# A change to a kernel

A Trainium2 kernel in raw Bass. Each change is traced through the code before it is run; then its result is given, and at the end why.

## The inputs

From the reference program:

~~~python
kernel_name = 'mk_seq_postln_d2_jaxref_r8_7fea7b'
~~~

The reference program's inputs, by name, type and shape:

~~~text
L0_attn_x: float32 [8, 256, 256]
L0_attn_in_proj_w: float32 [768, 256]
L0_attn_in_proj_b: float32 [768]
L0_attn_short_w: float32 [768, 1, 3]
L0_attn_short_b: float32 [768]
L0_attn_mlp_w0: float32 [64, 3]
L0_attn_mlp_b0: float32 [64]
L0_attn_sin_freq: float32 [1, 64]
L0_attn_mlp_w1: float32 [64, 64]
L0_attn_mlp_b1: float32 [64]
L0_attn_mlp_w2: float32 [64, 64]
L0_attn_mlp_b2: float32 [64]
L0_attn_mlp_w3: float32 [256, 64]
L0_attn_filter_bias: float32 [256]
L0_attn_out_proj_w: float32 [256, 256]
L0_attn_out_proj_b: float32 [256]
L0_ffn_W1: float32 [1024, 256]
L0_ffn_W2: float32 [256, 1024]
L0_ffn_W3: float32 [1024, 256]
L1_attn_Wq: float32 [256, 256]
L1_attn_Wk: float32 [256, 64]
L1_attn_Wv: float32 [256, 64]
L1_attn_Wo: float32 [256, 256]
L1_ffn_w_gate: float32 [256, 64]
L1_ffn_w_shared_up: float32 [256, 128]
L1_ffn_w_shared_down: float32 [64, 256]
L1_ffn_w_up: float32 [64, 256, 64]
L1_ffn_w_down: float32 [64, 32, 256]
~~~

## The kernel

This version passes the check below. Parts that the changes do not touch are left out, as marked.

~~~python
from contextlib import ExitStack
import concourse.bass as bass
from concourse import mybir
F32 = mybir.dt.float32
F32R = mybir.dt.float32r
BF16 = mybir.dt.bfloat16
U32 = mybir.dt.uint32
I32 = mybir.dt.int32
ALU = mybir.AluOpType
ACT = mybir.ActivationFunctionType
AX_X = mybir.AxisListType.X
P = 128
NB, L, D = 8, 256, 256
TOK = NB * L
LT = L // P
# ... lines 16 to 23 left out
E, EH, HS = 64, 32, 64
TOPK, CAP = 6, 128
EPT = P // EH
ET = E // EPT
# ... lines 28 to 41 left out
ROUNDS = 4
ROW_BANKS = (1, 3, 4, 7)
RTOK = TOK // ROUNDS
GROUPS = ET
XBUF, YBUF = 4, 3
DENSE = NB - 1
# ... lines 48 to 50 left out
def mixed_kernel(nc, x, xT, w_in, conv, mlp, w_out, b_out, w1, w3, w2, wqv, wo, wgate, ident_in, mats, decay, wexp,
                 out):
    with ExitStack() as ctx:
# ... lines 54 to 63 left out
        xtok = keep_sb("xtok", [P, NB * LT, D])
# ... lines 65 to 78 left out
        before = keep_sb("before", [P, E], BF16)
# ... lines 80 to 84 left out
        gshared = keep_sb("gshared", [HS, RTOK])
        vshared = keep_sb("vshared", [HS, RTOK])
# ... lines 87 to 90 left out
        dests_both = keep_sb("dests", [P, 2, LT, TOPK])
# ... lines 92 to 132 left out
        slot_int, own_int, dest_int = x3s[:, 0, 0:E].bitcast(I32), x3s[:, 0, E:2 * E].bitcast(I32), \
            x3s[:, 1, 0:LT * TOPK].bitcast(I32)
# ... lines 135 to 156 left out
        rs2 = sb("rs2", [P, LT, HQ + HKV])
        qpad = sb("qpad", [P, LT, G, HKV, 2, DH], F32R)
        kpad = sb("kpad", [P, LT, 2, HKV, 2, DH], F32R)
        identr = sb("identr", [P, P], F32R)
        vaug = sb("vaug", [P, LT, HKV, 32])
        QT = sb("QT", [P, G, L], F32R)
        KT = sb("KT", [P, 2, L], F32R)
        yT = sb("yT", [P, G, L])
        ynT = yT[:, 0:DT, :]
        rden = sb("rden", [P, LT, G, HKV])
        store_q = sb("store_q", [P, LT * G * P])
        sq, = views(store_q, (LT, QV))
        qn, kn = views(store_q, (LT, HQ * DH), (LT, HKV * DH))
        ytok, = views(store_q, (LT, HQ * DH))
        arg, turns, hf = lnC[0:FO, 0, :], lnC[0:FO, 1, :], lnC_in[0:FO, 0, :]
        layers_memory.close()
        def d_sb(name, shape, dt=F32):
            return keep_sb("mix_" + name, shape, dt)
        wex = d_sb("wex", [P, ET + 1, 3 * D])
        hshared = d_sb("hshared", [HS, TOK])
        gx = d_sb("gx", [P, XBUF, EPT, RW])
        gxT = d_sb("gxT", [P, 2, 2, 2 * D])
        gth = d_sb("gth", [P, 2, CAP])
        gh = d_sb("gh", [P, 2, CAP])
        gy = d_sb("gy", [P, YBUF, EPT, D])
        mine = d_sb("mine", [P, ET, EPT, TOPK])
        both = d_sb("both", [P, ET, EPT, 2, TOPK])
        gate_dest = d_sb("gate_dest", [P, ET, EPT, 2])
        where = d_sb("where", [P, ET, EPT], U32)
        parts = wex[:, 0:ET, :].rearrange("p (n t a) w -> p n t (a w)", n=4, t=LT)
        in_gx = gx.rearrange("p x e r -> p (x e r)")[:, 0:LT * TOPK * D].rearrange("p (t w) -> p t w", t=LT)
        in_gy = gy.rearrange("p y e d -> p (y e d)").rearrange("p (t w) -> p t w", t=LT)
        in_xT = x3T[:, :, 0:TOPK * D]
        back = [in_gx, in_gy, in_xT, parts[:, 0], parts[:, 1], parts[:, 2], parts[:, 3]]
        layers_end = d_sb("layers_end", [P, 320])
        dth = d_sb("dth", [P, 2, L])
        dh = d_sb("dh", [P, 2, L])
# ... lines 194 to 199 stand in the diff
        ps = ctx.enter_context(nc.psum_tensor("ps", [P, 8, 512], F32))
        bank = [ps[:, n, :] for n in range(8)]
        s_mat, s_filt, s_conv, s_u, s_wout, s_x, s_xT, s_w2l, s_wc = (sem("s_" + n) for n in (
            "mat", "filt", "conv", "u", "wout", "x", "xT", "w2l", "wc"))
        s_decay = sem("s_decay")
        s_wb = [sem("s_w1"), sem("s_w3")]
        s_zero, s_sent, s_wex = sem("s_zero"), sem("s_sent"), sem("s_wex")
        s_wexs = sem("s_wexs")
        s_gx = [sem(f"s_gx{n}") for n in range(XBUF)]
        s_gy = [sem(f"s_gy{n}") for n in range(YBUF)]
        s_back = [sem(f"s_back{n}") for n in range(DENSE)]
        s_out = [sem(f"s_out{n}") for n in range(2)]
        i_dve, i_pool, i_pe, i_act = (sem("i_" + n) for n in ("dve", "pool", "pe", "act"))
        i_w13hi, i_w13 = sem("i_w13hi"), sem("i_w13")
        i_w2 = sem("i_w2")
        i_w2pe = sem("i_w2pe")
        i_w2done = sem("i_w2done")
        i_bias2 = sem("i_bias2")
        i_zero = sem("i_zero")
        i_ids = sem("i_ids")
        i_pads = sem("i_pads")
        i_bout = sem("i_bout")
        names = """a_full a_proj a_free a_u a_conv a_vT a_vtok a_Vr a_Yr a_Yi a_yx a_ln a_x1hi a_x1T a_dve a_pool a_var
                   a_rstd a_kept a_Vi b_full b_free b_th b_g b_h b_ln b_x2T b_dve b_pool b_var b_rstd
                   b_kept c_qv c_sq c_ms c_rs c_q c_v c_qt c_qtc c_ktc c_s c_p c_pv c_y c_den c_ssum c_yn c_wo c_ss
                   c_rms c_wod c_tr c_x3 c_dve c_pool r_pool r_var r_rstd r_kept r_ln c_lg c_sc c_pick c_pos c_key
# ... lines 226 to 232 stand in the diff
                self.eng, self.s, self.per, self.n = eng, s, per, 0
            def begin(self, b):
                if self.n and self.per is None:
                    self.per = self.n
                self.b, self.n = b, 0
            def link(self, ins):
                self.n += 1
                ins.then_inc(self.s, 1)
            def settle(self):
                self.eng.wait_ge(self.s, self.n if self.per is None else self.b * self.per + self.n)
        def at(eng, name, b, k, per):
            eng.wait_ge(S[name], b * per + k)
        def ago(eng, name, b, k, per):
            if not (isinstance(b, int) and b == 0):
                eng.wait_ge(S[name], (b - 1) * per + k)
        def hold():
            nc.vector.memset(scratch[:, :], 0.0)
        def tiles(b):
            return bass.ds(b * LT, LT)
        def toks(b):
            return bass.ds(b * L, L)
        def halves(t):
            return t.rearrange("p (a n) -> p a n", a=2)
        ORDER = """R.ln1 A.u0 A.c0 B.up0 R.ln2 C.qv A.u1 A.c1 B.up1 R.tr A.u2 A.c2 R.logit B.up2 B.up3 C.q A.vT B.up4
                   B.up5 A.real C.qt A.imag S.send B.up6 C.s0 B.up7 C.s1 A.mix C.p0 C.s2 R.route B.down0 B.down1
                   A.back R.pos C.p1 R.slot A.out C.s3 C.p2 C.p3 A.ln1 A.ln2 B.down2 C.den B.down3 B.ln1 C.spread
                   B.ln2 A.tr R.copy C.out0 C.out1 C.square B.tr""".split()
        FIRST = """F.0 F.1 A.u0 A.u1 F.2 A.c0 A.c1 A.u2 F.3 F.8 A.vT F.12 A.c2 A.real F.4 F.5 A.imag A.Yr F.6 N.u0 N.u1
                   A.mix F.13 N.e0 N.c0 A.back N.e1 N.c1 F.14 A.out N.u2 A.ln1 F.15 A.ln2 F.7 A.tr N.e2""".split()
        SECOND = """F.10 A.vT B.up0 A.real B.up1 A.imag F.11 B.up2 B.up3 F.9 A.Yr B.up4 B.up5 A.mix B.up6 B.up7 A.c2
                    A.back B.down0 B.down1 A.out A.ln1 A.ln2 B.down2 B.down3 B.ln1 A.tr B.ln2 B.tr""".split()
        LAST_BUT_ONE = """R.ln1 B.up0 R.ln2 C.qv B.up1 R.tr B.up2 R.logit B.up3 S.send C.q B.up4 C.qt B.up5
                          B.up6 C.s0 C.s1 C.p0 C.s2 R.route B.up7 B.down0 B.down1 R.pos C.p1 R.slot R.copy C.s3
                          T.early C.p2 C.p3 C.den B.down2 B.down3 C.spread B.ln1 C.out0 C.out1 B.ln2 C.square
                          B.tr""".split()
        LAST = """R.ln1 C.qv R.ln2 S.rest C.nw C.q R.tr R.logit R.copy H.0 H.e0 R.route R.pos C.qt H.1 R.slot C.kt C.s0
                  H.d0 C.s1 T.send C.p0 C.s2 C.p1 K.0 C.s3 C.p2 H.e1 C.p3 H.d1 H.2 H.e2 C.den H.d2 K.1 C.spread C.out0
                  C.out1 C.square X.begin""".split()
        EXPERTS = """R.ln1 K.2 X.first R.ln2 X.1 R.tr R.logit X.2 R.route R.pos X.3 R.gates H.3""".split() + \
            [f"X.{n}" for n in range(LAG, GROUPS + LAG + 1)]
        def layers(eng, steps, after_first=None):
# ... lines 274 to 284 left out
            with eng.Fori(4, NB) as i:
                turn(i, i - 1, i - 2, i - 3, i - 4)
            turn(None, NB - 1, NB - 2, NB - 3, NB - 4, LAST_BUT_ONE)
            turn(None, None, NB - 1, NB - 2, NB - 3, LAST)
            turn(None, None, None, NB - 1, None, EXPERTS)
        def sent_before(eng, b):
            if not (isinstance(b, int) and b in (0, NB - 2)):
                eng.wait_ge(s_sent, b * 16 * LT * TOPK)
        def first_two_through(eng):
            at(eng, "a_kept", NB - 1, 1, 1)
            at(eng, "b_kept", NB - 1, 1, 1)
            at(eng, "b_x2T", NB - 1, 1, 1)
        def message_of(b):
            return (send_6, slots_6) if isinstance(b, int) and b == NB - 2 else (send, slots)
# ... lines 299 to 302 left out
        def at_last(b):
            return isinstance(b, int) and b == NB - 1
# ... lines 305 to 312 left out
        def _(sp):
# ... lines 314 to 319 left out
            sp.dma_start(xtok[:, :, :], x).then_inc(s_x, 16)
# ... lines 321 to 332 left out
            sp.dma_start(routed.rearrange("(p r) w -> p r w", p=P),
                         zero[:, 0:D].unsqueeze(1).broadcast_to([P, TOK * TOPK // P, D])).then_inc(s_zero, 16)
            first_two_through(sp)
            sp.dma_start(wex[:, ET, :], wexp[ET, :, 0:3 * D]).then_inc(s_wexs, 16)
            sp.dma_start(wex[:, 0:ET, :], wexp[0:ET, :, 0:3 * D].rearrange("j p w -> p j w")).then_inc(s_wex, 16)
            sp.wait_ge(s_sent, DENSE * 16 * LT * TOPK)
# ... lines 339 to 348 left out
            at(sp, "h_up", ROUNDS - 1, 1, 1)
            for b in range(DENSE):
                if b >= 3:
                    sp.wait_ge(S["q_dn"], 4 * (b - 2))
                rows = routed[b * L * TOPK:(b + 1) * L * TOPK, :].rearrange("(t p k) d -> p t (k d)", p=P, k=TOPK)
                sp.dma_start(back[b], rows).then_inc(s_back[b], 16)
            for n in range(2):
                sp.wait_ge(s_out[n], 16 * (NB // 2))
        @block.scalar
        def _(act):
# ... lines 359 to 376 left out
            def a_u(b, part):
# ... lines 378 to 380 left out
                for q in range(2):
                    m = 4 - 2 * part + q
                    nc.scalar.activation(u[:, m, 2:L + 2], columns[:, q, :], ACT.Identity,
                                         bias=bin_sb[:, m:m + 1])
                    last = nc.scalar.activation(uc[:, m, :], columns[:, q, :], ACT.Identity,
                                                bias=bias2[:, m:m + 1], scale=sw[:, 2, m:m + 1])
# ... lines 387 to 400 left out
            def b_th(b, h):
# ... lines 402 to 406 left out
                nc.scalar.activation(th[:, h % 2, :], bank[1 + h % 2][:, 0:L], ACT.Tanh, scale=0.5)\
# ... lines 408 to 412 left out
            def c_sq(b):
                at(act, "c_qv", b, 1, 1)
                ago(act, "c_ssum", b, 1, 1)
                for t in range(LT):
                    last = nc.scalar.activation(sq[:, t, :], bank[3 + t][:, 0:QV], ACT.Square, scale=DH ** -0.5)
# ... lines 418 to 440 left out
            def c_ss(b):
                at(act, "c_wo", b, 1, 1)
                at(act, "c_ms", b, 1, 1)
                for t in range(LT):
                    last = nc.scalar.activation(sq[:, t, 0:D], halves(bank[5])[:, t, :], ACT.Square,
                                                scale=D ** -0.5)
# ... lines 447 to 460 left out
            def c_sc(b):
                at(act, "c_lg", b, 1, 1)
                ago(act, "c_pick", b, 1, 1)
                nc.scalar.activation(rep[:, :, :], bank[5][:, 0:LT * E].rearrange("p (t e) -> p t e", t=LT),
                                     ACT.Tanh, scale=0.5).then_inc(S["c_sc"], 1)
            def h_act(r):
# ... lines 467 to 470 left out
                nc.scalar.activation(gshared[:, :], shared_bank(r)[0:HS, :], ACT.Tanh, scale=0.5).then_inc(S["h_th"], 1)
                nc.scalar.activation(vshared[:, :], shared_bank(r)[HS:2 * HS, :], ACT.Copy).then_inc(S["h_v"], 1)
            steps = {**{f"F.{k}": lambda _, k=k: f_sine(k) for k in range(3)}, "A.u0": lambda b: a_u(b, 0),
# ... lines 474 to 477 left out
                     **{f"H.e{r}": lambda _, r=r: h_act(r) for r in range(ROUNDS - 1)}, "H.3": lambda _: h_act(ROUNDS - 1),
# ... lines 479 to 490 left out
            def g_tanh(j):
# ... lines 492 to 494 left out
                nc.scalar.activation(gth[:, j % 2, :], bank[0][:, 0:CAP], ACT.Tanh, scale=0.5)\
                    .then_inc(S["g_th"], 1)
            def g_rows(j):
# ... lines 498 to 501 left out
                for i in (0, 1):
                    last = nc.scalar.activation(gy[:, j % YBUF, i, :], bank[ROW_BANKS[i]][:, 0:D], ACT.Copy,
                                                scale=gate_dest[:, j, i, 0:1])
                last.then_inc(S["g_ya"], 1)
            def q_tanh(k):
                act.wait_ge(S["q_up"], k + 1)
                if k >= 2:
                    act.wait_ge(S["q_g"], k - 1)
                nc.scalar.activation(dth[:, k % 2, :], bank[5][:, 0:L], ACT.Tanh, scale=0.5).then_inc(S["q_th"], 1)
            def q_widen(k):
                if k == 0:
                    at(act, "c_gates", 0, 1, 1)
                if k >= 2:
                    act.wait_ge(S["q_gt"], k - 1)
                nc.scalar.activation(wide[:, k % 2, :, :].rearrange("p t (e h) -> p t e h", e=EPT),
                                     kept[:, :, k * EPT:(k + 1) * EPT].unsqueeze(3).broadcast_to([P, LT, EPT, EH]),
                                     ACT.Copy).then_inc(S["q_wide"], 1)
            def x_begin():
                g_half(0, 0)
                g_half(0, 1)
            def x_step(n):
                if LAG <= n < GROUPS + LAG:
                    q_tanh(n - LAG)
                if n + 1 < GROUPS:
                    g_half(n + 1, 0)
                if n < GROUPS:
                    g_tanh(n)
                if 2 <= n <= GROUPS:
                    g_rows(n - 1)
                if n + 1 < GROUPS:
                    g_half(n + 1, 1)
                if LAG <= n < GROUPS + LAG - 1:
                    q_widen(n - LAG + 1)
            steps["R.gates"] = lambda _: q_widen(0)
            def x_first():
                g_tanh(0)
                g_half(1, 0)
                g_half(1, 1)
                g_rows(0)
            steps["X.begin"] = lambda _: x_begin()
            steps["X.first"] = lambda _: x_first()
# ... lines 543 to 548 stand in the diff
        def _(pe):
            mm, tr = nc.tensor.matmul, nc.tensor.transpose
            ident = ident_sb[:, :]
            def f_pe(k):
                if k == 0:
                    pe.wait_ge(s_filt, 16)
                    mm(bank[3][0:FO, 0:L], m0, pos_sb, start=True, stop=True).then_inc(i_pe, 1)
                elif k < 3:
                    pe.wait_ge(i_act, k)
                    mm(bank[3][0:FO, 0:L], (m1, m2)[k - 1], hf, start=True, stop=True).then_inc(i_pe, 1)
                elif k == 3:
                    pe.wait_ge(i_act, 3)
                    for t in range(LT):
                        last = mm(halves(bank[3])[:, t, :], hf[:, t * P:(t + 1) * P], m3, start=True, stop=True)
                    last.then_inc(i_pe, 1)
                else:
                    pe.wait_ge(i_dve, 20)
                    pe.wait_ge(s_mat, 32)
                    for q, (first, wide) in enumerate((("cos_t", "cos_w"), ("msin_t", "msin_w"))):
                        view = halves(bank[1 + q])
                        mm(view[:, 0, :], mat[first], taps[:, 0, :], start=True, stop=True)
                        mm(view[:, 1, :], mat[first], taps[:, 1, :], start=True, stop=False)
                        mm(view[:, 1, :], mat[wide], taps[:, 0, :], start=False, stop=True).then_inc(i_pe, 1)
            def hadamard():
                pe.wait_ge(i_w2, 6)
                at(pe, "a_u", 1, 3, 3)
                at(pe, "a_vtok", 1, 1, 1)
                for q in range(HT // 2):
                    mm(bank[4 + q][:, :], mat["had"], w2_tmp[:, 2 * q:2 * q + 2, :].rearrange("p a d -> p (a d)"),
                       start=True, stop=True).then_inc(i_w2pe, 1)
            def loaded():
                pe.wait_ge(i_w13, 4)
                pe.wait_ge(s_wc, 160)
                pe.wait_ge(s_xT, 16)
            def a_u(b, part):
                if at_first(b):
                    if part == 0:
                        pe.wait_ge(s_u, 32)
                elif at_second(b):
# ... lines 588 to 591 left out
                for q in range(2):
                    m = 4 - 2 * part + q
                    for c in range(DT):
                        last = mm(halves(a_bank(b, part))[:, q, :], win[:, c, m * P:(m + 1) * P], xT0[:, c, toks(b)],
# ... lines 596 to 603 left out
            def a_vT(b):
                if at_first(b):
                    at(pe, "a_u", 0, 1, 3)
                elif at_second(b):
# ... lines 608 to 613 left out
                for t in range(LT):
                    for m in range(DT):
                        last = tr(halves(a_bank(b, 3))[:, t, m * P:(m + 1) * P], vT[:, m, t * P:(t + 1) * P], ident)
                last.then_inc(S["a_full"], 1)
            def a_dft(b, k):
# ... lines 619 to 622 left out
                last = mm(bank[0][:, :], mat[("cos_t", "msin_t")[k]],
                          vtok[:, :, :].rearrange("p t d -> p (t d)"), start=True, stop=True)
                last.then_inc(S["a_full"], 1)
            def a_idft(b):
# ... lines 627 to 629 left out
                for m in range(DT):
                    for t in range(LT):
                        o = halves(bank[0])[:, m, t * P:(t + 1) * P]
                        mm(o, Yr[:, t, m * P:(m + 1) * P], mat["icos"], start=True, stop=False)
                        last = mm(o, Yi[:, t, m * P:(m + 1) * P], mat["imsin"], start=False, stop=True)
                last.then_inc(S["a_full"], 1)
            def a_out(b):
# ... lines 637 to 640 left out
                for t in range(LT):
                    for m in range(DT):
                        last = mm(halves(bank[0])[:, t, :], yx[:, m, t * P:(t + 1) * P], wout[:, m, :],
                                  start=m == 0, stop=m == DT - 1)
                last.then_inc(S["a_full"], 1)
            def turn_rows(dst, src, b, normed):
                for t in range(LT):
                    at(pe, normed, b, t + 1, 2)
                    for m in range(DT):
                        last = tr(halves(dst)[:, m, t * P:(t + 1) * P], src[:, t, m * P:(m + 1) * P], ident)
# ... lines 651 to 654 left out
            def b_up(b, h):
# ... lines 656 to 659 left out
                elif h == 0:
# ... lines 661 to 663 left out
                for q in range(2):
                    for n, (w, v) in enumerate(((w13hi, x1hi), (w13hi, x1lo), (w13lo, x1hi))):
                        for c in range(DT):
                            last = mm(halves(bank[1 + h % 2])[:, q, :], w[:, q, c, h * P:(h + 1) * P], v[:, c, :],
                                      start=c + n == 0, stop=c == DT - 1 and n == 2)
                last.then_inc(S["b_full"], 1)
            def b_down(b, part):
# ... lines 671 to 674 left out
                for h in hidden:
                    last = mm(halves(bank[1])[:, t, :], hT[:, h, t * P:(t + 1) * P], w2_sb[:, h, :],
# ... lines 677 to 684 left out
            def c_qv(b):
                at(pe, "b_x2T", b, 1, 1)
                ago(pe, "c_yn", b, 2, 2)
                for t in range(LT):
                    for c in range(DT):
                        last = mm(bank[3 + t][:, 0:QV], x2T[:, c, t * P:(t + 1) * P], wqv_sb[:, c, :],
                                  start=c == 0, stop=c == DT - 1)
                last.then_inc(S["c_qv"], 1)
            def c_qt(b):
                at(pe, "c_v", b, 1, 1)
                ago(pe, "c_sc", b, 1, 1)
                for t in range(LT):
                    at(pe, "c_q", b, t + 1, 2)
                    for g in range(G):
                        mm(halves(bank[5 + g // 2])[:, g % 2, t * P:(t + 1) * P],
                           qpad[:, t, g, :, :, :].rearrange("p h s d -> p (h s d)"), identr[:, :], start=True, stop=True)
                    for s in range(2):
                        last = mm(halves(bank[7])[:, s, t * P:(t + 1) * P],
# ... lines 703 to 705 left out
            def c_s(b, n):
# ... lines 707 to 712 left out
                for s in range(2):
                    for h in range(HKV):
                        r = slice(32 * h, 32 * h + 32)
                        last = mm(bank[3 + h][:, :], KT[r, s, t * P:(t + 1) * P],
# ... lines 717 to 720 left out
            def c_pv(b, n):
                if n == 2:
                    at(pe, "c_y", b, 1, 2)
                for i in range(4):
                    if i % 2 == 0:
                        at(pe, "c_p", b, 2 * n + 1 + i // 2, 8)
                    last = mm(bank[7][32 * i:32 * i + 32, :], vaug[:, n % 2, i, :], prob[n % 2][:, i, :],
                              start=n % 2 == 0, stop=n % 2 == 1, skip_group_check=True)
                last.then_inc(S["c_pv"], 1)
            def c_den(b):
                at(pe, "c_y", b, 2, 2)
                at(pe, "c_p", b, 8, 8)
                for t in range(LT):
                    for g in range(G):
                        last = tr(bank[3 + t][:, g * P:(g + 1) * P], yT[:, g, t * P:(t + 1) * P], ident)
                last.then_inc(S["c_den"], 1)
            def c_back(b):
                for t in range(LT):
                    at(pe, "c_yn", b, t + 1, 2)
                    for m in range(DT):
                        last = tr(halves(bank[6])[:, m, t * P:(t + 1) * P], ytok[:, t, m * P:(m + 1) * P], ident)
                last.then_inc(S["c_back"], 1)
            def c_wo(b, t):
                at(pe, "c_ynT", b, 1, 1)
                for m in range(DT):
                    last = mm(halves(bank[5])[:, t, :], ynT[:, m, t * P:(t + 1) * P], wo_sb[:, m, :],
# ... lines 747 to 752 left out
            def c_lg(b):
                at(pe, "c_x3", b, 1, 2)
                for t in range(LT):
                    for c in range(DT):
                        last = mm(bank[5][:, t * E:(t + 1) * E], x3s[:, c, t * P:(t + 1) * P], wg_sb[:, c, :],
                                  start=c == 0, stop=c == DT - 1)
                last.then_inc(S["c_lg"], 1)
            def c_pos(b):
                at(pe, "c_pick", b, 1, 1)
                there = bank[2]
                if isinstance(b, int) and b == DENSE:
                    there = bank[6]
                    at(pe, "k_add", ROUNDS - 2, 1, 2)
                if isinstance(b, int) and b >= NB - 2:
                    at(pe, "b_x2T", NB - 1, 1, 1)
# ... lines 768 to 773 left out
                mm(there[:, 0:E], trib[:, :], picked[:, 0, :], start=True, stop=False)
                mm(there[:, 0:E], onesb[:, :], before[:, :], start=False, stop=True)
                mm(there[:, E:2 * E], trib[:, :], picked[:, 1, :], start=True, stop=False)
                mm(there[:, E:2 * E], onesb[:, :], picked[:, 0, :], start=False, stop=False)
                mm(there[:, E:2 * E], onesb[:, :], before[:, :], start=False, stop=True).then_inc(S["c_pos"], 1)
            def h_pe(r):
# ... lines 780 to 783 left out
                if r == 2:
                    at(pe, "h_h", 0, 1, 1)
                    at(pe, "k_add", 0, 1, 2)
                elif r == 3:
                    at(pe, "c_key", DENSE, 1, 1)
                for c in range(DT):
                    last = mm(shared_bank(r)[:, :], wex[:, ET, c * P:(c + 1) * P], x3T[:, c, r * RTOK:(r + 1) * RTOK],
                              start=c == 0, stop=c == DT - 1)
                last.then_inc(S["h_up"], 1)
            def k_pe(r):
                at(pe, "h_h", r, 1, 1)
                if r == 0:
                    at(pe, "c_key", NB - 2, 1, 1)
                elif r == 1:
                    at(pe, "k_add", 0, 2, 2)
                else:
                    at(pe, "k_add", 1, 1, 2)
                for b in (2 * r, 2 * r + 1):
                    for t in range(LT):
                        n = b * LT + t
                        last = mm(halves(added_bank(b))[:, t, :], hshared[:, n * P:(n + 1) * P],
                                  wex[0:HS, ET, 2 * D:3 * D], start=True, stop=True)
                last.then_inc(S["k_mm"], 1)
            steps = {**{f"K.{n}": lambda _, n=n: k_pe(n) for n in range(ROUNDS - 1)},
# ... lines 808 to 810 left out
                     "A.real": lambda b: a_dft(b, 0), "A.imag": lambda b: a_dft(b, 1), "A.back": a_idft,
# ... lines 812 to 815 left out
                     "R.pos": c_pos, **{f"H.{r}": lambda _, r=r: h_pe(r) for r in range(ROUNDS)},
# ... lines 817 to 819 left out
            def g_turn(j, h):
                if h == 0:
                    pe.wait_ge(s_gx[j % XBUF], 16 * (j // XBUF + 1))
                if j == 0 and h == 0:
                    at(pe, "k_add", 1, 2, 2)
                else:
                    pe.wait_ge(S["g_x"], 2 * j + h)
                for i in (0, 1):
                    for c in range(DT):
                        last = tr(bank[2][:, (i * DT + c) * P:(i * DT + c + 1) * P],
                                  gx[:, j % XBUF, 2 * h + i, c * P:(c + 1) * P], ident)
                last.then_inc(S["g_tr"], 1)
            def g_up(j):
                if j == 0:
                    pe.wait_ge(s_wex, 16)
                    at(pe, "h_h", ROUNDS - 2, 1, 1)
# ... lines 836 to 838 left out
                for q in range(2):
                    for c in range(DT):
                        for i in range(EPT):
                            cols = slice(q * D + c * P + i * EH, q * D + c * P + (i + 1) * EH)
                            n = (i % 2 * DT + c) * CAP
                            last = mm(bank[0][i * EH:(i + 1) * EH, q * CAP:(q + 1) * CAP], wex[:, j, cols],
                                      gxT[:, j % 2, i // 2, n:n + CAP], start=c == 0, stop=c == DT - 1,
                                      skip_group_check=True)
                last.then_inc(S["g_up"], 1)
            def g_down(j):
                pe.wait_ge(S["g_h"], j + 1)
                if j == 0:
                    at(pe, "k_add", ROUNDS - 2, 2, 2)
# ... lines 852 to 854 left out
                for i in range(EPT):
                    k = slice(i * EH, (i + 1) * EH)
                    last = mm(bank[ROW_BANKS[i]][:, 0:D], gh[k, j % 2, :], wex[k, j, 2 * D:3 * D], start=True, stop=True)
                last.then_inc(S["g_dn"], 1)
            def q_up(k):
                if k == 0:
                    at(pe, "c_x3", DENSE, 2, 2)
                    at(pe, "c_sc", DENSE, 1, 1)
                else:
                    pe.wait_ge(S["q_v"], k)
                for q in range(2):
                    for c in range(DT):
                        last = mm(halves(bank[5])[:, q, :], wex[:, k, q * D + c * P:q * D + (c + 1) * P],
                                  x3T[:, c, DENSE * L:(DENSE + 1) * L], start=c == 0, stop=c == DT - 1)
                last.then_inc(S["q_up"], 1)
            def q_gates(k):
# ... lines 871 to 874 left out
                for t in range(LT):
                    last = tr(bank[0][:, D + t * P:D + (t + 1) * P], wide[:, k % 2, t, :], ident)
                last.then_inc(S["q_gt"], 1)
            def q_down(k):
                if k == 0:
                    at(pe, "h_h", ROUNDS - 1, 1, 1)
                    for t in range(LT):
                        n = DENSE * LT + t
                        mm(halves(bank[6])[:, t, :], hshared[:, n * P:(n + 1) * P], wex[0:HS, ET, 2 * D:3 * D],
                           start=t == 0, stop=False, skip_group_check=True)
                pe.wait_ge(S["q_h"], k + 1)
                for t in range(LT):
                    last = mm(halves(bank[6])[:, t, :], dh[:, k % 2, t * P:(t + 1) * P], wex[:, k, 2 * D:3 * D],
                              start=False, stop=k == ET - 1, skip_group_check=True)
                last.then_inc(S["q_dn"], 1)
            def x_begin():
                g_turn(0, 0)
                g_turn(0, 1)
            def x_step(n):
                if LAG <= n < GROUPS + LAG:
                    q_up(n - LAG)
                if n + 1 < GROUPS:
                    g_turn(n + 1, 0)
                if LAG <= n < GROUPS + LAG:
                    q_gates(n - LAG)
                if n < GROUPS:
                    g_up(n)
                if 2 <= n <= GROUPS:
                    g_down(n - 1)
                if n + 1 < GROUPS:
                    g_turn(n + 1, 1)
                if n > LAG:
                    q_down(n - LAG - 1)
            def x_first():
                g_up(0)
                g_turn(1, 0)
                g_turn(1, 1)
                g_down(0)
            steps["X.begin"] = lambda _: x_begin()
            steps["X.first"] = lambda _: x_first()
# ... lines 915 to 934 stand in the diff
            setup = Chain(dve, i_dve)
            setup.begin(0)
            dve.wait_ge(s_conv, 16)
            V.memset(u[:, :, 0:2], 0.0).then_inc(i_bias2, 1)
            V.tensor_tensor(bias2[:, :], bin_sb, sw[:, 2, :], ALU.mult).then_inc(i_bias2, 1)
            dve.wait_ge(i_bias2, 2)
            V.tensor_tensor(bias2[:, :], bias2[:, :], sbias, ALU.add).then_inc(i_bias2, 1)
            dve.wait_ge(s_filt, 16)
            def f_argument(k):
                dve.wait_ge(i_pe, k + 1)
                setup.link(V.tensor_scalar(arg, bank[3][0:FO, 0:L], mb[:, k:k + 1], mb[:, 3:4], ALU.add, ALU.mult))
                setup.settle()
                setup.link(V.tensor_scalar(turns, arg, 1.0 / TWO_PI, ROUND, ALU.mult, ALU.add))
                setup.settle()
                setup.link(V.tensor_scalar(turns, turns, ROUND, None, ALU.subtract))
                setup.settle()
                for part in (TWO_PI_HI, TWO_PI_LO):
                    setup.link(V.scalar_tensor_tensor(out=arg, in0=turns, scalar=-part, in1=arg,
                                                      op0=ALU.mult, op1=ALU.add))
                    setup.settle()
                setup.link(V.tensor_scalar(arg, arg, PI_SAFE, -PI_SAFE, ALU.min, ALU.max))
            def f_taps():
                dve.wait_ge(i_pe, 4)
                dve.wait_ge(s_decay, 16)
                setup.link(V.tensor_tensor(taps[:, :, :], halves(bank[3]), decay_sb[:, :, :], ALU.mult))
                setup.settle()
                setup.link(V.tensor_tensor(taps[0:1, 0, :], taps[0:1, 0, :], fb, ALU.add))
            def f_spectra():
                dve.wait_ge(i_pe, 5)
                setup.link(V.tensor_copy(Kr[:, :, :], halves(bank[1])))
                dve.wait_ge(i_pe, 6)
                setup.link(V.tensor_copy(Ki[:, :, :], halves(bank[2])))
                setup.settle()
            f_steps = {"F.0": lambda _: f_argument(0), "F.1": lambda _: f_argument(1), "F.2": lambda _: f_argument(2),
                       "F.3": lambda _: f_taps(), "F.4": lambda _: f_spectra()}
            def w13_rest(q, c):
                dve.wait_ge(i_w13hi, q + 1)
                V.tensor_tensor(w13lo[:, q, c, :], w13raw[:, q, c, :], w13hi[:, q, c, :].bitcast(F32), ALU.subtract)\
# ... lines 973 to 1046 left out
            def a_ln(b):
# ... lines 1048 to 1050 left out
                V.tensor_tensor(lnA_in[:, :, :], halves(bank[0]), xtok[:, tiles(b), :],
# ... lines 1052 to 1073 left out
            def b_ln(b):
                at(dve, "b_full", b, 9, 10)
                at(dve, "a_kept", b, 1, 1)
                V.tensor_tensor(lnB_in[:, :, :], halves(bank[1]), xtok[:, tiles(b), :], ALU.add)\
# ... lines 1078 to 1157 left out
            def r_ln(b):
# ... lines 1159 to 1162 left out
                for t in range(LT):
                    row = xtok[:, bass.ds(b * LT + t, 1), :].rearrange("p o d -> p (o d)")
# ... lines 1165 to 1173 left out
            def r_ln2(b):
                ago(dve, "c_tr", b, 1, 1)
                ago(dve, "r_kept", b, 1, 1)
                ago(dve, "c_copy", b, 1, 1)
                norm("R", b, lnC_in, lnC)
            def c_route(b):
# ... lines 1180 to 1187 left out
                ch.link(V.tensor_reduce(tsum[:, :], top[:, :, 0:TOPK], AX_X, ALU.add))
                ch.link(V.memset(top[:, :, TOPK:8], -1.0))
# ... lines 1190 to 1201 left out
            def c_slots(b):
# ... lines 1203 to 1206 left out
                last_batch = isinstance(b, int) and b == DENSE
# ... lines 1208 to 1226 left out
            def r_message(b):
# ... lines 1228 to 1243 left out
                for t in range(LT):
                    for k in range(TOPK):
                        n = t * TOPK + k
# ... lines 1247 to 1253 left out
            def h_dve(r):
# ... lines 1255 to 1258 left out
                h = hshared[:, r * RTOK:(r + 1) * RTOK]
                V.scalar_tensor_tensor(out=gshared[:, :], in0=gshared[:, :], scalar=1.0, in1=shared_bank(r)[0:HS, :],
# ... lines 1261 to 1264 left out
            def k_dve(r):
                at(dve, "k_mm", r, 1, 1)
                for b in (2 * r, 2 * r + 1):
                    at(dve, "r_kept", b, 1, 1)
                    V.tensor_tensor(xtok[:, tiles(b), :], halves(added_bank(b)), xtok[:, tiles(b), :], ALU.add)\
                        .then_inc(S["k_add"], 1)
            steps = {**{f"K.{n}": lambda _, n=n: k_dve(n) for n in range(ROUNDS - 1)},
                     **f_steps, "A.c0": lambda b: a_conv(b, 0), "A.c1": lambda b: a_conv(b, 1),
                     "A.c2": lambda b: a_conv(b, 2), "A.imag": lambda b: None if isinstance(b, int) and b < 2 else a_Yr(b), "A.Yr": a_Yr, "A.mix": a_Yi, "A.back": a_yx, "A.ln1": a_ln, "A.ln2": a_ln2,
# ... lines 1274 to 1276 left out
                     **{f"H.d{r}": lambda _, r=r: h_dve(r) for r in range(ROUNDS - 1)}, "H.3": lambda _: h_dve(ROUNDS - 1),
# ... lines 1278 to 1280 left out
            def g_meta(j):
                dve.wait_ge(s_gx[j % XBUF], 16 * (j // XBUF + 1))
                row = gx[:, j % XBUF, :, :]
                V.tensor_tensor(mine[:, j, :, :], row[:, :, CODE:CODE + TOPK], own[:, j * EPT:(j + 1) * EPT].unsqueeze(2)
                                .broadcast_to([P, EPT, TOPK]), ALU.is_equal).then_inc(S["g_mt"], 1)
                dve.wait_ge(S["g_mt"], 4 * j + 1)
                V.tensor_tensor(both[:, j, :, :, :], row[:, :, GATE:RW].rearrange("p e (q k) -> p e q k", q=2),
                                mine[:, j, :, :].unsqueeze(2).broadcast_to([P, EPT, 2, TOPK]), ALU.mult)\
# ... lines 1289 to 1316 left out
                V.scalar_tensor_tensor(out=h, in0=dth[:, k % 2, :], scalar=1.0, in1=bank[5][:, 0:L],
                                       op0=ALU.add, op1=ALU.mult).then_inc(S["q_g"], 1)
                dve.wait_ge(S["q_g"], k + 1)
                V.tensor_tensor(h, h, bank[5][:, L:2 * L], ALU.mult).then_inc(S["q_v"], 1)
            def q_gate(k):
                dve.wait_ge(S["q_gt"], k + 1)
                dve.wait_ge(S["q_v"], k + 1)
                h = dh[:, k % 2, :]
                V.tensor_tensor(h, h, bank[0][:, D:D + L], ALU.mult).then_inc(S["q_h"], 1)
            def x_step(n):
                dense = LAG <= n < GROUPS + LAG
                if dense:
                    q_hidden(n - LAG)
                if n + 1 < GROUPS:
                    g_meta(n + 1)
                if n < GROUPS:
                    g_hidden(n)
                if dense:
                    q_gate(n - LAG)
                if 2 <= n <= GROUPS:
                    g_rows(n - 1)
            def x_first():
                g_hidden(0)
                g_meta(1)
                g_rows(0)
            steps["X.begin"] = lambda _: g_meta(0)
            steps["X.first"] = lambda _: x_first()
            steps.update({f"X.{n}": lambda _, n=n: x_step(n) for n in range(GROUPS + LAG + 1)})
            steps.update({step: lambda _, n=n: w2_across(n) for n, step in enumerate(("F.8", "F.10", "F.11"))})
            layers(dve, steps)
            def e_sum(s):
                if s >= 2:
                    at(dve, "e_ln", s - 2, LT, LT)
                total = lnE_in[:, s % 2, :, :]
                if s == 0:
                    dve.wait_ge(S["q_dn"], ET)
                    at(dve, "r_kept", DENSE, 1, 1)
                    V.tensor_tensor(total, halves(bank[6]), xtok[:, tiles(DENSE), :], ALU.add)\
# ... lines 1355 to 1370 stand in the diff
                last.then_inc(S["e_acc"], 1)
                at(dve, "e_acc", s, 2, 2)
                hold()
# ... lines 1374 to 1392 stand in the diff
            Gp = nc.gpsimd
            Gp.memset(onesb[:, :], 1.0)
            Gp.memset(before[:, :], 0.0)
            Gp.memset(mhalf[:, :], -0.5)
            Gp.memset(rms_eps[:, :], RMS_EPS)
            Gp.memset(ln_eps[:, :], LN_EPS)
            Gp.memset(send[:, LT - 1, :], 0.0).then_inc(i_zero, 1)
            Gp.memset(dests_step[:, :, :], float(L * TOPK))
            Gp.iota(slot_int[:, :], pattern=[[-CAP, E]], base=NSLOT, channel_multiplier=0)
            Gp.iota(own_int[:, :], pattern=[[-CAP, E]], base=NSLOT, channel_multiplier=-1)
            Gp.iota(dest_int[:, :], pattern=[[P * TOPK, LT], [1, TOPK]], base=-L * TOPK - NOWHERE,
                    channel_multiplier=TOPK).then_inc(i_ids, 1)
            pool.wait_ge(i_ids, 1)
            Gp.tensor_copy(slot_base[:, :], slot_int[:, :])
            Gp.tensor_copy(own[:, :], own_int[:, :])
            Gp.tensor_copy(dests[:, :, :].rearrange("p t k -> p (t k)"), dest_int[:, :]).then_inc(i_ids, 1)
            Gp.memset(kpad[:, :, :, :, :, :].bitcast(F32), 0.0)
            Gp.memset(vaug[:, :, :, :], 0.0).then_inc(i_pool, 1)
            pool.wait_ge(i_pool, 1)
            Gp.memset(vaug[:, :, :, DH:DH + 1], 1.0)
            pool.wait_ge(s_mat, 32)
            Gp.tensor_copy(identr[:, :], ident_sb[:, :])
            Gp.tensor_copy(trib[:, :], mat["tri"]).then_inc(i_pads, 1)
            def with_bias(some):
                pool.wait_ge(s_x, 32)
                for t in some:
                    last = Gp.tensor_tensor(out=xtok[:, t, :], in0=xtok[:, t, :], in1=bout[:, :], op=ALU.add)
                last.then_inc(i_bout, 1)
            def rstd_of(key, b):
                k = key.lower()
                at(pool, k + "_var", b, 1, 1)
                ago(pool, k + "_ln", b, 2, 2)
                Gp.tensor_tensor(out=rstd[key][:, :], in0=mv[key][:, :, 1], in1=ln_eps[:, :], op=ALU.add)\
                    .then_inc(S[k + "_pool"], 1)
                at(pool, k + "_pool", b, 1, 1)
                Gp.tensor_tensor(out=rstd[key][:, :], in0=rstd[key][:, :], in1=mhalf[:, 0:LT], op=ALU.pow)\
                    .then_inc(S[k + "_rstd"], 1)
            def keep(key, b, src):
                k = key.lower()
                at(pool, k + "_ln", b, 2, 2)
                Gp.tensor_copy(xtok[:, tiles(b), :], src[:, :, :]).then_inc(S[k + "_kept"], 1)
# ... lines 1434 to 1458 left out
            def c_before(b):
                if isinstance(b, int) and b == DENSE:
# ... lines 1461 to 1467 left out
            def r_send(b, first=0, end=LT * TOPK):
                row, to = message_of(b)
                if first == 0:
# ... lines 1471 to 1473 left out
                    goes = row[:, :, DEST:DEST + TOPK]
# ... lines 1475 to 1479 left out
                for n in range(first, end):
                    t, k = n // TOPK, n % TOPK
# ... lines 1482 to 1485 left out
            def g_scatter(j):
# ... lines 1487 to 1489 left out
                for i in range(EPT):
                    Gp.indirect_dma_start(
                        out=routed, out_offset=bass.IndirectOffsetOnAxis(ap=where[:, j, i:i + 1], axis=0),
                        in_=gy[:, j % YBUF, i, :], in_offset=None, bounds_check=TOK * TOPK - 1, oob_is_err=False)\
# ... lines 1494 to 1502 left out
            steps["F.7"] = lambda _: with_bias(range(2 * LT, NB * LT))
            layers(pool, steps)
            def e_half(b):
                pool.wait_ge(s_back[b], 16)
                if b >= 2:
                    pool.wait_ge(S["e_acc"], 2 * b - 1)
                k = TOPK // 2
                rows = [back[b][:, :, n * D:(n + 1) * D] for n in range(k, TOPK)]
                Gp.tensor_tensor(out=half[:, b % 2, :, :], in0=rows[0], in1=rows[1], op=ALU.add)\
                    .then_inc(S["e_p"], 1)
                at(pool, "e_p", b, 1, 1)
                Gp.tensor_tensor(out=half[:, b % 2, :, :], in0=half[:, b % 2, :, :], in1=rows[2], op=ALU.add)\
                    .then_inc(S["e_half"], 1)
            def e_power(b):
                at(pool, "e_var", b, 1, 1)
                Gp.tensor_tensor(out=rstdE[:, b % 2, :], in0=mvE[:, b % 2, :, 1], in1=ln_eps[:, :], op=ALU.add)\
                    .then_inc(S["e_pow"], 1)
                at(pool, "e_pow", b, 1, 1)
                Gp.tensor_tensor(out=rstdE[:, b % 2, :], in0=rstdE[:, b % 2, :], in1=mhalf[:, 0:LT], op=ALU.pow)\
                    .then_inc(S["e_rstd"], 1)
            e_power(0)
            for b in range(DENSE):
                e_half(b)
                if b:
                    e_power(b)
            e_power(NB - 1)
def kernel(**inputs):
# ... lines 1530 to 1542 left out
    wexp = np.zeros((ET + 1, P, EW), up.dtype)
    for q, part in enumerate((up[:, :, :EH], up[:, :, EH:])):
        a = part.reshape(ET, EPT, DT, P, EH).transpose(0, 3, 2, 1, 4)
        wexp[:ET, :, q * D:(q + 1) * D] = a.reshape(ET, P, D)
    wexp[:ET, :, 2 * D:3 * D] = v["L1_ffn_w_down"].reshape(ET, P, D)
    wexp[:ET, :, 3 * D:] = n[None, :, None] % E == EPT * np.arange(ET)[:, None, None] + n[None, None, :] // EH
    shared = v["L1_ffn_w_shared_up"].reshape(DT, P, 2, HS)
    for c in range(DT):
        for q in range(2):
            wexp[ET, :, c * P + q * HS:c * P + (q + 1) * HS] = shared[c, :, 1 - q]
    wexp[ET, :HS, 2 * D:3 * D] = v["L1_ffn_w_shared_down"]
# ... lines 1554 to 1607 left out
    return r.results[0]["out_0"].reshape(NB, L, D)
~~~

## The check

Each version is built for the chip and then run in the instruction-level simulator with its race detector on. The run must end, and the outputs must be finite and agree with the reference within bounds. A version can fail by a data race, a semaphore race, a deadlock, NaN or inf, wrong values, a read of memory that it has not written, or a refusal by the build. The simulator fills memory that was never written with NaN and refuses most reads of bytes that still belong to an earlier tile.

## Change 1, to the kernel above

~~~diff
--- before.py
+++ after.py
@@ -194,6 +194,7 @@
         wide = d_sb("wide", [P, 2, LT, P])
         half = d_sb("half", [P, 2, LT, D])
         lnE, lnE_in = d_sb("lnE", [P, 2, LT, D]), d_sb("lnE_in", [P, 2, LT, D])
+        shiftE = d_sb("shiftE", [P, 2, LT])
         statE, mvE, rstdE = d_sb("statE", [P, 2, LT, 6]), d_sb("mvE", [P, 2, LT, 2]), d_sb("rstdE", [P, 2, LT])
         xdisp = nc.dram_tensor("xdisp", (NSLOT, RW), F32, kind="Internal").ap()
         routed = nc.dram_tensor("routed", (TOK * TOPK, D), F32, kind="Internal").ap()
@@ -226,7 +227,7 @@
                    c_slot c_copy c_ids c_before c_cnt r_dve c_rden c_back c_ynT
                    g_mt h_up h_th h_v h_g h_h g_tr g_x g_up g_th g_g g_h g_dn g_ya g_yb
                    k_mm k_add c_gates q_wide q_up q_gt q_th q_g q_v q_h q_dn
-                   e_pe e_half e_p e_sum e_acc e_var e_pow e_rstd e_ln""".split()
+                   e_pe e_half e_p e_shift e_acc e_var e_pow e_rstd e_ln""".split()
         S = {n: sem(n) for n in names}
         class Chain:
             def __init__(self, eng, s, per=None):
@@ -543,6 +544,14 @@
             steps.update({f"X.{n}": lambda _, n=n: x_step(n) for n in range(GROUPS + LAG + 1)})
             layers(act, steps)
             for s, b in enumerate((DENSE, *range(DENSE))):
+                if s < NB - 1:
+                    at(act, "e_shift", s, 1, 1)
+                    if s >= 2:
+                        act.wait_ge(s_out[s % 2], 16 * (s // 2))
+                    for t in range(LT):
+                        nc.scalar.activation(lnE[:, s % 2, t, :], lnE_in[:, s % 2, t, :], ACT.Identity,
+                                             bias=shiftE[:, s % 2, t:t + 1], scale=rstdE[:, s % 2, t:t + 1])\
+                            .then_inc(S["e_ln"], 1)
                 at(act, "e_ln", s, LT, LT)
                 act.dma_start(out[:, b * LT:(b + 1) * LT, :], lnE[:, s % 2, :, :]).then_inc(s_out[s % 2], 16)
         @block.tensor
@@ -915,20 +924,24 @@
             steps.update({f"X.{n}": lambda _, n=n: x_step(n) for n in range(GROUPS + LAG + 1)})
             steps["F.9"] = lambda _: hadamard()
             layers(pe, steps, loaded)
+            at(pe, "r_kept", DENSE, 1, 1)
+            at(pe, "k_add", ROUNDS - 2, 2, 2)
             for b in range(DENSE):
-                for t in range(LT):
-                    n = b * LT + t
-                    if n >= 4:
-                        pe.wait_ge(S["e_sum"], n - 3)
-                    sums = bank[n % 4][:, 0:D]
-                    if b == DENSE - 1:
-                        mm(sums, hshared[:, n * P:(n + 1) * P], wex[0:HS, ET, 2 * D:3 * D], start=True, stop=False)
-                    if t == 0:
-                        pe.wait_ge(s_back[b], 16)
-                    for k in range(TOPK // 2):
-                        last = mm(sums, ident, back[b][:, t, k * D:(k + 1) * D],
-                                  start=k == 0 and b < DENSE - 1, stop=k == TOPK // 2 - 1)
-                    last.then_inc(S["e_pe"], 1)
+                if b == 0:
+                    pe.wait_ge(s_back[b], 16)
+                elif b >= 4:
+                    at(pe, "e_acc", b - 3, 1, 2)
+                mm(bank[b % 4][:, :], ident, xtok[:, tiles(b), :], start=True, stop=False, skip_group_check=True)
+                if b == DENSE - 1:
+                    for t in range(LT):
+                        n = b * LT + t
+                        mm(halves(bank[b % 4])[:, t, :], hshared[:, n * P:(n + 1) * P], wex[0:HS, ET, 2 * D:3 * D],
+                           start=False, stop=False, skip_group_check=True)
+                pe.wait_ge(s_back[b], 16)
+                for k in range(TOPK // 2):
+                    last = mm(bank[b % 4][:, :], ident, back[b][:, :, k * D:(k + 1) * D], start=False,
+                              stop=k == TOPK // 2 - 1, skip_group_check=True)
+                last.then_inc(S["e_pe"], 1)
         @block.vector
         def _(dve):
             V = nc.vector
@@ -1355,16 +1368,9 @@
                         .then_inc(S["e_acc"], 1)
                 else:
                     b = s - 1
-                    if b == 0:
-                        at(dve, "k_add", ROUNDS - 2, 2, 2)
-                    for t in range(LT):
-                        n = b * LT + t
-                        dve.wait_ge(S["e_pe"], n + 1)
-                        V.tensor_tensor(lnE_in[:, s % 2, t, :], bank[n % 4][:, 0:D], xtok[:, n, :], ALU.add)\
-                            .then_inc(S["e_sum"], 1)
-                    dve.wait_ge(S["e_sum"], (b + 1) * LT)
                     at(dve, "e_half", b, 1, 1)
-                    V.tensor_tensor(total, total, half[:, b % 2, :, :], ALU.add).then_inc(S["e_acc"], 1)
+                    at(dve, "e_pe", b, 1, 1)
+                    V.tensor_tensor(total, halves(bank[b % 4]), half[:, b % 2, :, :], ALU.add).then_inc(S["e_acc"], 1)
                 at(dve, "e_acc", s, 1, 2)
                 for t in range(LT):
                     last = V.bn_stats(statE[:, s % 2, t, :], lnE_in[:, s % 2, t, :])
@@ -1374,19 +1380,22 @@
                 for t in range(LT):
                     last = V.bn_aggr(mvE[:, s % 2, t, :], statE[:, s % 2, t, :])
                 last.then_inc(S["e_var"], 1)
+            def e_shift(s):
+                at(dve, "e_rstd", s, 1, 1)
+                V.scalar_tensor_tensor(out=shiftE[:, s % 2, :], in0=mvE[:, s % 2, :, 0], scalar=-1.0,
+                                       in1=rstdE[:, s % 2, :], op0=ALU.mult, op1=ALU.mult).then_inc(S["e_shift"], 1)
             def e_norm(s):
                 at(dve, "e_rstd", s, 1, 1)
-                if s >= 2:
-                    dve.wait_ge(s_out[s % 2], 16 * (s // 2))
+                dve.wait_ge(s_out[s % 2], 16 * (s // 2))
                 for t in range(LT):
                     V.tensor_scalar(lnE[:, s % 2, t, :], lnE_in[:, s % 2, t, :], mvE[:, s % 2, t, 0:1],
                                     rstdE[:, s % 2, t:t + 1], ALU.subtract, ALU.mult).then_inc(S["e_ln"], 1)
             e_sum(0)
-            e_norm(0)
+            e_shift(0)
             for s in range(1, NB):
                 e_sum(s)
                 if s > 1:
-                    e_norm(s - 1)
+                    e_shift(s - 1)
             e_norm(NB - 1)
         @block.gpsimd
         def _(pool):
~~~

### Trace

1. The diff, in order.
   - New tile `shiftE` [P, 2, LT], 16 bytes per partition.
   - Semaphore name `e_sum` becomes `e_shift`, so the count is unchanged.
   - ACT tail: for s = 0..6, two activations write `lnE[:, s % 2, t, :]` and increment `e_ln`. The DMA wait and `s_out` stay.
   - PE tail: one bank per batch, `bank[b % 4]`. It adds `xtok` through `ident`, then hshared for b = 6, then three `back` blocks. `e_pe` rises once per batch.
   - DVE `e_sum`: one PSUM + `half` add into `lnE_in`.
   - DVE `e_shift` is new, and `e_norm` runs only for s = 7.

2. `xtok` as a PE operand. Could PE read it before it is final? `k_dve` for r = 0..2 updates batches 0..5, giving six increments of `k_add`. `at(pe, "k_add", ROUNDS - 2, 2, 2)` waits for 2*2+2 = 6. Batch 6 gets no k_add, and its hshared part enters through PE instead. `at(pe, "r_kept", DENSE, 1, 1)` waits for 8, which covers Pool's copies through batch 7. Both waits close the read.

3. Entry into banks 0..3. At b = 0 PE first waits `s_back[0] >= 16`. The earlier DVE reader of bank 0 is `q_gate`. PE's last `q_down` waits `q_h` at ET, and that increment comes from the same q_gate instruction that reads the bank. Row results in banks 1 and 3 had to be read before `gy` was scattered, and SP waits on sends before the return load in the printed part, and likely on scatters too in those of its lines that are left out. The old tail opened the same banks behind the same `s_back[0]` wait.

4. Accumulation. At b = 0 the first matmul has start=True over all 512 fp32 columns, exactly one 2 KiB bank. The others have start=False. At b = 6 the two hshared products add into columns 0..255 and 256..511 of bank 2. Per the Trainium skill's PSUM page, first_mm clears the bank's bits and its own write sets them, so every later product adds. One group is open per bank. The rhs is [P, 2, 256] against an output [P, 512]: both have 512 elements, and the moving maximum is 512. The printed lines do not show whether the builder compares ranks.

5. Bank reuse. `e_acc` rises twice per s. b = 4 waits 1*2+1 = 3, which is the sum of s = 1, reader of batch 0 in bank 0. b = 5 waits 5, reader of bank 1. b = 6 waits 7, which is s = 3, reader of batch 2 in bank 2. Each reader finishes before the rewrite. DVE at s waits `e_pe >= b + 1`, and PE makes one increment per batch, so b = 6 waits 7. The counts match.

6. `half`, `lnE_in` and the statistics. Pool's e_half(b) waits `e_acc >= 2b - 1`, the sum of s = b-1, which read half slot (b-2)%2. That closes. e_sum(2) waits `e_ln >= 2`, after ACT has read lnE_in slot 0. e_sum(7) waits 12, after ACT s = 5. mvE, rstdE and shiftE slots are rewritten only after that wait. The same chain protects Pool's e_power, because `e_var` follows it. The DVE add has one PSUM input and one SBUF input, which is legal.

7. `shiftE`. The writer waits `at(dve, "e_rstd", s, 1, 1)`, and e_rstd follows e_var, so mean and rstd have landed. ACT waits `e_shift >= s + 1`, after which both scale and bias are written. The result is rstd*x - mean*rstd, the same normalisation. Calls are e_shift(0), then s-1 = 1..6: seven increments against ACT's waits 1..7. No name is unwritten.

8. Deadlock. e_sum(1) needs PE batch 0 and half 0. e_sum(2) needs ACT s = 0, which needs e_shift(0), already issued. e_sum(7) needs e_ln 12, which needs e_shift(5), issued in loop trip s = 6. ACT's s = 6 needs e_shift(6), which follows e_sum(7). e_norm(7) needs e_rstd 8 and `s_out[1] >= 48`, the DMAs of s = 1, 3, 5. No cycle forms.

9. The output buffer. ACT s = 2 waits `s_out[0] >= 16`, and s = 6 waits 48 for s = 0, 2, 4. DVE s = 7 waits `s_out[1] >= 48` before overwriting slot 1. Both destinations are free when rewritten.

10. `e_ln` now has two incrementing engines. ACT makes 2 for each of s = 0..6, total 14. DVE makes 2 in e_norm(7), total 16. ACT's DMA guard is `at(act, "e_ln", s, LT, LT)`: 2 at s = 0, 8 at s = 3, 14 at s = 6, 16 at s = 7. Can DVE's increments arrive before ACT's two for s = 6?
   - DVE issues e_sum(7), which waits e_ln 12, that is ACT s = 5.
   - It issues e_shift(6), which releases ACT's s = 6.
   - e_norm(7) then waits e_rstd 8, from Pool after DVE's e_var, with no ACT work of s = 6 in that chain.
   - It waits `s_out[1] >= 48`, completed by the s = 5 DMA, which ACT issues before its s = 6 activations.
   - No wait names ACT s = 6.

11. With e_ln at 12, both engines may add to it. ACT may still be held at `s_out[0] >= 48` or be inside its activations while DVE adds 13 and 14. ACT's own wait for 14 can then be met by one ACT and one DVE increment, or by both from DVE. ACT program order does not rescue this, since an issued activation is not a completed one and the wait exists to detect completion. The DMA of `lnE[:, 0]` could then read slot 0 before its last activation lands. The final wait for 16 needs all increments and is sound.

12. Weighing. PE sums, bank reuse, shapes by count, operand placement and slot waits close. The open fault is the s = 6 wait on `e_ln >= 14`, which unordered ACT and DVE increments can satisfy. The ambiguity is in the ordering on every schedule, while an early DMA read is only its possible consequence. The forecast is a semaphore race reported on `e_ln`; the remaining doubt is whether the detector reports it when timing happens to favour ACT.

Verdict before the run: it fails with a semaphore race (chance of passing: 17 in 100).

### Result

The version failed with a semaphore race.

~~~text
SemaphoreRace: Activation (I-1143) waits for semaphore $255 e_ln >= 14, which can be met by Activation (I-1140) (incremented it to 13), Activation (I-1141) (incremented it to 14) and also by DVE (I-5532) (incremented it to 15), DVE (I-5533) (incremented it to 16): on hardware the wait may pass after either.
~~~

## Trying a fix

Steps 10 and 11 found this fault. I-1140 and I-1141 are ACT's s = 6 increments, I-1143 its wait for 14, and I-5532 and I-5533 come from `e_norm(NB - 1)`. DVE's increments must follow the counted 14; waiting there needs no semaphore beyond $255.

~~~diff
--- before.py
+++ after.py
@@ -1388,4 +1388,5 @@
                 at(dve, "e_rstd", s, 1, 1)
                 dve.wait_ge(s_out[s % 2], 16 * (s // 2))
+                at(dve, "e_ln", s - 1, LT, LT)
                 for t in range(LT):
                     V.tensor_scalar(lnE[:, s % 2, t, :], lnE_in[:, s % 2, t, :], mvE[:, s % 2, t, 0:1],
~~~

For s = 7 the new wait is 6 * 2 + 2 = 14, which only ACT's fourteen increments can supply. DVE's two then come after both increments that ACT's wait counts, so they cannot replace them. ACT's s = 6 needs `e_shift(6)`, already issued, and the output DMAs of s = 0, 2 and 4, so no cycle forms. No semaphore or memory is added. A hidden fault in left-out lines or wrong values is the remaining risk. Chance of passing: 90 in 100.

The patched version passed the check.

The run confirms that the added wait removes the reported race and brings out no other failure; the patched version was not run on a chip. The patch cures the fault, since DVE's two increments now follow both that ACT's wait counts. It gives up the overlap of `e_norm(NB - 1)` with ACT's s = 6 activations. ACT keeps its share of the normalisation, and the printed code shows no other place to mend.

## Why change 1 failed

The deciding rule is the checker's: a wait for at least a count must not be open to increments other than those it is meant to see. An extra increment is safe when it is ordered after the wait, or after the increments that the wait counted. Before the change, the printed `e_ln` increments were all DVE's.

A chip is exposed too: the Trainium skill's PSUM page says the sequencer waits only for dispatch, so the store could read slot 0 early and send stale rows (not run).

The trace in hindsight. The forecast was right, and steps 10 and 11 decided it. The recounts hold: `k_add` 6 and `r_kept` 8 in step 2, `e_acc` 3, 5 and 7 in step 5, `e_ln` 12 in steps 6 and 8, `s_out` 48 in step 9. Step 3 leaned partly on SP lines left out and did not treat bank 2's earlier use by `g_turn`. Step 4 left the builder's rank comparison open; the run got past the build. The result settles the doubt in step 12 about whether the detector reports the ambiguity. The patched version, which adds one wait to the failing one, supports steps 2 to 9 in the simulator only.

To carry over. When a change moves part of a loop's work to another engine but keeps one completion semaphore, list the increments by engine. For each wait at an intermediate count, check that the other engine's increments are ordered after the ones it is meant to see, or after the wait itself.
